# A change to a kernel

A Trainium2 kernel in raw Bass. Each change is traced through the code before it is run; then its result is given, and at the end why.

## The inputs

From the reference program:

~~~python
kernel_name = 'mk_conv_preact_d2_conv_nchw256_r2_909901'
_drawn_inputs = setup_inputs
def setup_inputs(seed: int=0):
    np.random.seed(seed)
    _w = jnp.asarray
    def _rec_inputs():
        import jax
        import jax.numpy as jnp
        _gk = jax.random.key(seed)
        x = -0.000125 + 0.9999 * jax.random.normal(jax.random.fold_in(_gk, 1), (2, 128, 128, 128), jnp.float32)
        return x
    x = _rec_inputs()
    def _L0_conv_setup():
        import jax, jax.numpy as jnp
        import numpy as np
        DIM = 128
        NUM_HEADS = 16
        WS = 8
        key = jax.random.key(seed)
        ks = jax.random.split(key, 6)
        B, C, H, W = (2, DIM, 128, 128)
        std = 1.0 / np.sqrt(C)
        x = jax.random.normal(ks[0], (B, C, H, W), dtype=jnp.float32)
        ac_w = jax.random.normal(ks[1], (C,), dtype=jnp.float32) * std
        ac_b = jax.random.normal(ks[2], (C,), dtype=jnp.float32) * 0.01
        qkv_w = jax.random.normal(ks[3], (3 * C, C), dtype=jnp.float32) * std
        proj_w = jax.random.normal(ks[4], (C, C), dtype=jnp.float32) * std
        proj_b = jax.random.normal(ks[5], (C,), dtype=jnp.float32) * 0.01
        return {'x': x, 'ac_w': ac_w, 'ac_b': ac_b, 'qkv_w': qkv_w, 'proj_w': proj_w, 'proj_b': proj_b}
    _L0_conv_all = _L0_conv_setup()
    _L0_conv_in = {k: v for k, v in _L0_conv_all.items() if k in ('ac_w', 'ac_b', 'qkv_w', 'proj_w', 'proj_b')}
    del _L0_conv_all
    def _L1_conv_setup():
        import jax, jax.numpy as jnp
        import numpy as np
        key = jax.random.key(seed)
        k1, k2, k3 = jax.random.split(key, 3)
        B, C, H, Wd = (16, 128, 56, 56)
        inp = jax.random.normal(k1, (B, C, H, Wd), dtype=jnp.float32)
        W = jax.random.normal(k2, (C, C, 3, 3), dtype=jnp.float32) / np.sqrt(C * 9)
        bias = jax.random.uniform(k3, (C, 1, 1), dtype=jnp.float32)
        return {'inp': inp, 'W': W, 'bias': bias}
    _L1_conv_all = _L1_conv_setup()
    _L1_conv_in = {k: v for k, v in _L1_conv_all.items() if k in ('W', 'bias')}
    del _L1_conv_all
    return {'x': x, 'L0_conv_ac_w': _L0_conv_in['ac_w'], 'L0_conv_ac_b': _L0_conv_in['ac_b'], 'L0_conv_qkv_w': _L0_conv_in['qkv_w'], 'L0_conv_proj_w': _L0_conv_in['proj_w'], 'L0_conv_proj_b': _L0_conv_in['proj_b'], 'L1_conv_W': _L1_conv_in['W'], 'L1_conv_bias': _L1_conv_in['bias']}
def setup_inputs(seed=0):
    import zlib
    import numpy as np
    out = dict(_drawn_inputs(seed))
    spreads = {}
    factors = {'L0_conv_ac_b': 40.345, 'L0_conv_proj_b': 5.661}
    for name, (base, spread) in spreads.items():
        noise = np.random.default_rng([zlib.crc32(name.encode()), seed]).standard_normal(out[name].shape)
        drawn = base * np.exp(spread * noise) if base else spread * noise
        out[name] = jnp.asarray(drawn.astype(out[name].dtype))
    for name, factor in factors.items():
        out[name] = (out[name] * factor).astype(out[name].dtype)
    return out
~~~

## The kernel

This version passes the check below. Parts that the changes do not touch are left out, as marked.

~~~python
from contextlib import ExitStack
import concourse.bass as bass
from concourse import mybir
F32 = mybir.dt.float32
F16 = mybir.dt.float16
ALU = mybir.AluOpType
ACT = mybir.ActivationFunctionType
AX = mybir.AxisListType
P = 128
BATCH = 2
C = 128
SIDE = 128
PIX = SIDE * SIDE
HEADS, HD, WS = 16, 8, 8
WIN = WS * WS
GROUPS, GC = 32, 4
EPS = 1e-5
UW = 8
UT = UW * WIN
UCOL = UW * WS
ACROSS = SIDE // UCOL
UNITS = PIX // UT
HR, HG, HJ = 2, 4, 2
# ... lines 24 to 28 left out
HP = HEADS // 2
VC = 4 * HD
HALF = 256
BUFS = 3
# ... lines 33 to 39 left out
CROWS = 8
CUNITS = SIDE // CROWS
XROWS = CROWS + 1
RING = 2 * CROWS + 2
OUTS = 2
WIDE = SIDE + 2
TAPS = 9
PLANES = 4
ROW_TAPS = 3
MATS = PLANES * ROW_TAPS
# ... lines 50 to 52 left out
SEAM_G = UNITS + 4
SIDE_T = 26
def build(nc, x, ac_w, ac_b, qkv_w, proj_w, proj_b, conv_w, conv_b, out):
    stackd = nc.dram_tensor("stack_scratch", [BUFS, 2, P, PARTS, UT], F16, kind="Internal").ap()
    ctx = ExitStack()
    with ctx:
        def sb(name, shape, dt=F32):
            return ctx.enter_context(nc.sbuf_tensor(name, shape, dt))
        img = sb("img", [P, SIDE, SIDE])
        k_pl = sb("k_pl", [P, BUFS, HG, UT], F16)
        q_bd = sb("q_bd", [P, BUFS, HR, HG, HJ, UT], F16)
        v_ext = sb("v_ext", [P, BUFS, UW, HP // HJ, HJ + 1, VC // 2])
# ... lines 65 to 69 left out
        pw = sb("pw", [P, P])
        c_hi = sb("c_hi", [P, MATS, P], F16)
        c_lo = sb("c_lo", [P, MATS, P], F16)
# ... lines 73 to 75 left out
        vecs = sb("vecs", [P, 4])
        st = sb("st", [P, UNITS, 6])
        side_st = sb("side_st", [P, UNITS, 6])
# ... lines 79 to 81 left out
        ws = sb("ws", [P, 9])
# ... lines 83 to 90 left out
        guess = [part(4096 + HALF * h, HALF) for h in range(2)]
        o_n = part(4608, 512)
        res = part(5120, 512)
        quot = [part(5632 + 2 * HALF * h, 2 * HALF) for h in range(2)]
        scaled = [quot[h][:, 0:HALF] for h in range(2)]
        near = [quot[h][:, HALF:2 * HALF] for h in range(2)]
        ahead = [part(6656 + e * 1024, 1024) for e in range(2)]
        cx = part(8960, XROWS * WIDE).rearrange("p (r c) -> p r c", r=XROWS)
        plane = [part(i * XROWS * (SIDE // 2), XROWS * (SIDE // 2)).rearrange("p (r c) -> p r c", r=XROWS) for i in range(PLANES)]
# ... lines 100 to 105 stand in the diff
        mixed = part(3200, 2 * ROW_TAPS * C).rearrange("p (m k i) -> p m k i", m=2, k=ROW_TAPS)
        outer = part(5632, ROW_TAPS * C).rearrange("p (k i) -> p k i", k=ROW_TAPS)
        middle = part(6016, ROW_TAPS * C).rearrange("p (k i) -> p k i", k=ROW_TAPS)
        ones = work[0:2, 512:512 + P]
        ps = ctx.enter_context(nc.psum_tensor("ps", [P, 8, 512], F32))
        S_B, ST_B, PV_B, GA, GB = 0, 2, 4, 6, 7
# ... lines 112 to 114 left out
        def sem(name, per=1):
            s = ctx.enter_context(nc.semaphore(name))
            names[name] = (s, per)
            return s
        aff_done = sem("aff_done"); gpre_done = sem("gpre_done"); g32_done = sem("g32_done")
        g_hi_done = sem("g_hi_done"); g_lo_done = sem("g_lo_done")
        q_done = sem("q_done"); k_done = sem("k_done"); v_done = sem("v_done")
        q_hi_done = sem("q_hi_done"); q_lo_done = sem("q_lo_done")
        k_hi_done = sem("k_hi_done"); k_lo_done = sem("k_lo_done")
        v_out = sem("v_out", 4)
        q_sent = sem("q_sent", 32); k_sent = sem("k_sent", 32)
        q_in = sem("q_in", 64); k_in = sem("k_in", 32)
        s_done = sem("s_done", 4); max_done = sem("max_done", 4)
        mt_done = sem("mt_done"); m_hi_done = sem("m_hi_done"); m_lo_done = sem("m_lo_done")
# ... lines 129 to 135 stand in the diff
        x_hi_done = sem("x_hi_done", PLANES); x_lo_done = sem("x_lo_done", PLANES); carried = sem("carried")
        conv_done = sem("conv_done", PLANES); base_out = sem("base_out", 2); ends_out = sem("ends_out"); sums_out = sem("sums_out")
        cadd_done = sem("cadd_done", 2)
        out_done = [sem(f"out_done{e}", 16) for e in range(2)]; next_in = sem("next_in", 16); side_in = [sem(f"side_in{e}", 16) for e in range(2)]; side_done = sem("side_done", 2)
        w_in = sem("w_in"); x_in = [sem(f"x_in{i}") for i in range(LOADS)]
        pool_set = sem("pool_set"); pe_step = sem("pe_step"); act_step = sem("act_step")
        dve_step = sem("dve_step"); coef_ready = sem("coef_ready"); pads_zero = sem("pads_zero")
        aggr_done = sem("aggr_done"); gmean_done = sem("gmean_done"); dev_done = sem("dev_done")
        gvar_done = sem("gvar_done"); log_done = sem("log_done"); root_done = sem("root_done"); side_read = sem("side_read")
        amax_done = sem("amax_done"); diag_done = sem("diag_done"); scaled_done = sem("scaled_done"); mixed_done = sem("mixed_done"); weights_done = sem("weights_done")
        COUNTED = [n for n in names if n not in (
            "w_in pool_set pe_step act_step dve_step coef_ready pads_zero "
            "amax_done diag_done scaled_done aggr_done gmean_done dev_done gvar_done log_done root_done side_read weights_done mixed_done".split()) and not n.startswith("x_in")]
        def after(eng, s, unit, k=None):
            name = next(n for n, (h, _) in names.items() if h is s)
            per = names[name][1]
            eng.wait_ge(s, unit * per + (AHEAD * per + (per if k is None else k)))
        def pixels(u):
            return (u // ACROSS) * WS, (u % ACROSS) * UCOL
# ... lines 155 to 162 left out
        def side_strip(k):
            return (k + 2) % CUNITS
        block = ctx.enter_context(nc.Block())
        def iterations(b, one, late=None, at=0):
            for i in range(0 if b else -FIRST, UNITS + LAST):
                if i == at and late:
                    late()
                def live(lead):
                    d = i + lead
                    return 0 <= d < (UNITS if b or i >= UNITS else BATCH * UNITS)
                one(i, (i + b * UNITS) % BUFS, live)
        def conv_units(one):
            for t in range(CUNITS):
                one(t, t == 0, t == CUNITS - 1)
        def carries(b, t):
            return b * (CUNITS // 2 - 1) + (t - 1) // 2
        def ring_rows(t):
            at = CROWS * (t % 2)
            return slice(at + (1 if t == 0 else 2), at + RING - CROWS)
# ... lines 182 to 185 left out
        def outputs(buf, s):
            return buf.rearrange("p r (c e) -> p (r c) e", e=2)[:, :, s]
        def halves(buf):
            return buf.rearrange("p r (c e) -> p e (r c)", e=2)
        def v_heads(c, e):
            return ps[64 * e:64 * e + 64, GA, :].rearrange("p (a c k j d) -> p a c k j d", a=PAIRS, c=2, j=HJ, d=HD)[:, :, c, :, :, :]
        def v_columns(c, e, buf):
            return v_ext[64 * c:64 * c + 64, buf, e:UW:2, :, 0:HJ + 1:HJ, HD * c:HD * c + HD]
        A_SLOPE, A_OFF, A_MEAN, C_SLOPE, C_OFF, C_MINUS = 0, 1, 2, 3, 4, 5
        S_QKV, S_CONV, R_QKV, R_CONV, R_EXP, R_RES, R_MINUS, R_EPS = 0, 1, 2, 3, 4, 5, 6, 8
        @block.sync
        def _(sp):
            sp.dma_start(raw_qkv, qkv_w.rearrange("(t d) c -> d t c", t=3)).then_inc(w_in, 16)
            for c in range(2):
                sp.dma_start(raw_proj.rearrange("o (a j c d) -> o a j c d", j=HJ, c=2, d=HD)[:, :, :, c, :],
                             proj_w.rearrange("o (a c j d) -> o a c j d", c=2, j=HJ, d=HD)[:, :, c, :, :]).then_inc(w_in, 16)
            sp.dma_start(raw_conv, conv_w.rearrange("o i h w -> o i (h w)")).then_inc(w_in, 16)
            for i, v in enumerate((ac_w, ac_b, proj_b)):
                sp.dma_start(vecs[:, i:i + 1], v.rearrange("(c a) -> c a", a=1)).then_inc(w_in, 16)
            sp.dma_start(vecs[:, 3:4], conv_b.rearrange("c a b -> c (a b)")).then_inc(w_in, 16)
            rows = SIDE // LOADS
            for i in range(LOADS):
                sp.dma_start(img[:, rows * i:rows * i + rows, :], x[0, :, rows * i:rows * i + rows, :]).then_inc(x_in[i], 16)
            sp.wait_ge(pool_set, 9)
            for b in range(BATCH):
                def write(which, d, md, lo, sent):
                    after(sp, lo, d)
                    to = stackd[md, which]
                    sp.dma_start(to[:, 0:2, :], qk[:, 2 * which:2 * which + 2, :]).then_inc(sent, 16)
                    sp.dma_start(to[:, 2, :], qk[:, 1 + which, :]).then_inc(sent, 16)
                def queries_in(d, md):
                    after(sp, q_sent, d)
                    after(sp, st_done, d - BUFS)
                    after(sp, q_in, d - 1)
                    q_rows = stackd[md, 0].rearrange("(r g j d) s t -> r j (d s) g t", r=HR, g=HG, j=HJ)
                    for r in range(HR):
                        for j in range(HJ):
                            at = 64 * r + HROWS * j
                            sp.dma_start(q_bd[at:at + HROWS, md, r, :, j, :], q_rows[r, j]).then_inc(q_in, 16)
                def keys_in(d, md):
                    after(sp, k_sent, d)
                    after(sp, st_done, d - BUFS)
                    after(sp, k_in, d - 1)
                    k_rows = stackd[md, 1].rearrange("(r g a) s t -> r (a s) g t", r=HR, g=HG)
                    for r in range(HR):
                        sp.dma_start(k_pl[64 * r:64 * r + ROWS, md, :, :], k_rows[r]).then_inc(k_in, 16)
                def maxima(d, md):
                    after(sp, m_lo_done, d)
                    after(sp, st_done, d - BUFS)
                    for r in range(HR):
                        for k in range(2):
                            at = 64 * r + ROWS + k
                            sp.dma_start(q_bd[at:at + 1, md, r, :, :, :].rearrange("o g j (a t) -> o (g j a) t", a=PAIRS),
                                         m_pair[32 * r:32 * r + 32, k, :]).then_inc(m_in, 16)
                def one(i, m, live):
                    n = i + b * UNITS
                    for k in side_halves(i - 1) if b == 0 else ():
                        if k % 2 and k // 2 + 2 < CUNITS:
# ... lines 244 to 247 left out
                    if n != UNITS - 1:
                        onward(n, live)
                def onward(n, live):
                    if live(2):
                        maxima(n + 2, slot(n + 2))
                    if live(4):
                        after(sp, q_in, n + 1)
                        write(0, n + 4, slot(n + 4), q_lo_done, q_sent)
                        after(sp, k_in, n + 1)
                        write(1, n + 4, slot(n + 4), k_lo_done, k_sent)
                def side_load(k):
                    after(sp, side_done, k - 2)
                    row = side_strip(k) * CROWS
                    sp.dma_start(ahead[k % 2].rearrange("p (r c) -> p r c", r=CROWS),
                                 x[1, :, row:row + CROWS, :]).then_inc(side_in[k % 2], 16)
                def refill(t):
                    after(sp, out_done[t % 2], t // 2)
                    after(sp, next_in, t - 1)
                    sp.dma_start(img[:, t * CROWS:t * CROWS + CROWS, :],
                                 x[1, :, t * CROWS:t * CROWS + CROWS, :]).then_inc(next_in, 16)
                if b == 0:
                    side_load(0)
                    side_load(1)
                else:
                    onward(UNITS - 1, lambda lead: True)
                iterations(b, one, late=(lambda: refill(CUNITS - 1)) if b else None, at=2)
                def conv_one(t, top, bottom):
                    n = t + b * CUNITS
                    more = b + 1 < BATCH
                    after(sp, cadd_done, n)
                    after(sp, out_done[n % 2], n // 2 - 1)
                    sp.dma_start(out[b, :, t * CROWS:t * CROWS + CROWS, :], img[:, t * CROWS:t * CROWS + CROWS, :]).then_inc(out_done[n % 2], 16)
                    if more and t:
                        refill(t - 1)
                conv_units(conv_one)
            for e in range(2):
                after(sp, out_done[e], BATCH * CUNITS // 2 - 1)
        @block.gpsimd
        def _(pool):
# ... lines 287 to 310 left out
            g.memset(v_ext[:, :, :, :, :, :], 0.0).then_inc(pool_set, 1)
# ... lines 312 to 319 left out
            for b in range(BATCH):
                def quotient(d, h):
                    after(pool, quot_out, d, h + 1)
                    after(pool, proj_done, d - 1)
                    g.tensor_scalar(near[h], near[h], -2.0, None, ALU.add).then_inc(less_done, 1)
                    after(pool, less_done, d, h + 1)
                    g.tensor_tensor(o_n[:, HALF * h:HALF * h + HALF], near[h], scaled[h], ALU.mult).then_inc(o_done, 1)
                def weak_part(d):
                    after(pool, g_hi_done, d)
# ... lines 329 to 339 stand in the diff
                        g.tensor_tensor(here, here, res.rearrange("p (r c) -> p r c", r=WS), ALU.add).then_inc(x1_done, 1)
                    if live(-1):
                        quotient(n - 1, 0)
                iterations(b, one)
                def residual(t, n):
                    c = c_out[n % OUTS].rearrange("p r (c e) -> p (r c) e", e=2)
                    x1 = img[:, t * CROWS:t * CROWS + CROWS, :].rearrange("p r (c e) -> p (r c) e", e=2)
                    after(pool, sums_out, n)
                    if t + 3 < CUNITS:
                        after(pool, planes_done, n + 3, 2)
                    g.tensor_tensor(x1[:, :, 0], c[:, :, 0], x1[:, :, 0], ALU.add).then_inc(cadd_done, 1)
                    if t + 3 < CUNITS:
                        after(pool, planes_done, n + 3, 4)
                    g.tensor_tensor(x1[:, :, 1], x1[:, :, 1], c[:, :, 1], ALU.subtract).then_inc(cadd_done, 1)
# ... lines 354 to 360 stand in the diff
            a = nc.scalar
            for n in COUNTED:
                s, per = names[n]
                act.sem_inc(s, AHEAD * per)
            act.preload_act_table_set("natural_log_exp_and_others")
            def root(k, column, bank):
                act.wait_ge(gvar_done, k + 1)
                a.activation(sc[:, column + 5:column + 6], ps[:, bank + 1, 0:1], ACT.Ln, bias=ws[:, R_EPS:R_EPS + 1]).then_inc(log_done, 1)
# ... lines 369 to 373 left out
            a.copy(pw[:, :], ps[:, 1, 0:P]).then_inc(act_step, 1)
            for b in range(BATCH):
                if b == 0:
                    root(0, 0, NORM)
                def exps(d, p):
# ... lines 379 to 381 left out
                    a.activation(probs[h][:, p % 2, :], ps[:, ST_B:ST_B + 2, :].rearrange("p w t -> p (w t)"), ACT.Exp,
                                 scale=ws[:, R_EXP:R_EXP + 1]).then_inc(exp_done, 1)
                def guesses(d, h):
                    after(act, pv_done, d, 2 * h + 2)
                    after(act, quot_out, d - 1, h + 1)
                    a.activation(guess[h], ps[:, PV_B + h, HALF:2 * HALF], ACT.Ln).then_inc(ln_done, 1)
# ... lines 388 to 393 left out
                def strong_keys(d):
                    after(act, k_done, d)
                    after(act, k_sent, d - 1)
                    a.copy(qk[:, 2, :], ps[:, GB, :]).then_inc(k_hi_done, 1)
# ... lines 398 to 408 left out
                def strong_weights():
                    for j in range(MATS // 4):
                        act.wait_ge(pe_step, 5 + j)
                        a.copy(c_hi[:, 4 * j:4 * j + 4, :], ps[:, 2 + j, :].rearrange("p (t d) -> p t d", d=P)).then_inc(act_step, 1)
                def one(i, m, live):
                    n = i + b * UNITS
                    if live(-1):
# ... lines 416 to 422 stand in the diff
                                     ps[:, GB, :].rearrange("p (n y x) -> p n y x", y=WS, n=UW), ACT.Identity,
                                     scale=ws[:, R_RES:R_RES + 1], bias=vecs[:, 2:3]).then_inc(res_done, 1)
                    if live(-1):
                        guesses(n - 1, 1)
# ... lines 427 to 442 left out
                    if live(0):
                        exps(n, 2)
                        guesses(n, 0)
                iterations(b, one, late=None if b else strong_weights, at=W_AT + 2)
# ... lines 447 to 455 stand in the diff
                    def normed(t, n):
                        after(act, planes_done, n - 1)
                        last = XROWS - (1 if t == CUNITS - 1 else 0)
                        r = slice(new_rows(t).start, last)
                        a.activation(cx[:, r, 1:1 + SIDE], img[:, t * CROWS + r.start:t * CROWS + r.stop, :],
                                     ACT.Identity, scale=cf[:, C_SLOPE:C_SLOPE + 1], bias=cf[:, C_OFF:C_OFF + 1]).then_inc(cx_done, 1)
                    def high(i, t, n):
                        after(act, planes_done, n, i + 1)
                        if t % 2 == 0:
                            after(act, conv_done, n - 1, i + 1)
                        elif t > 1:
                            after(act, carried, carries(b, t - 2))
                        a.copy(x_hi[:, i, ring_rows(t), :], plane[i][:, new_rows(t), :]).then_inc(x_hi_done, 1)
                    if top:
                        act.wait_ge(coef_ready, 7 + b)
                        normed(t, n)
                        for i in range(PLANES):
                            high(i, t, n)
                        normed(t + 1, n + 1)
                    if not top:
                        bases(n - 1)
                    if not bottom:
                        for i in range(PLANES):
                            high(i, t + 1, n + 1)
                    if t + 2 < CUNITS:
                        normed(t + 2, n + 2)
                    if bottom:
# ... lines 483 to 485 left out
        def _(dve):
            v = nc.vector
            chain = [0]
            def link(ins):
                chain[0] += 1
                ins.then_inc(dve_step, 1)
                dve.wait_ge(dve_step, chain[0])
# ... lines 493 to 496 left out
            link(v.tensor_reduce(am[0:2, 2:3], ps[0:2, 0, 0:P], AX.X, ALU.max))
            dve.wait_ge(pool_set, 5)
            v.tensor_scalar(am[0:2, 4:6], ident[0:2, 0:2], am[0:2, 2:3], None, ALU.mult).then_inc(diag_done, 1)
            dve.wait_ge(pe_step, 2)
            link(v.tensor_scalar(am[:, 6:8], ps[:, 0, 0:2], TINY, None, ALU.max))
            link(v.reciprocal(ws[:, 6:8], am[:, 6:8]))
            for col, src, f in ((S_QKV, ws[:, 6:7], QKV_SCALE), (S_CONV, ws[:, 7:8], CONV_SCALE),
                                (R_QKV, am[:, 6:7], 1.0 / QKV_SCALE), (R_CONV, am[:, 7:8], 1.0 / CONV_SCALE)):
                link(v.tensor_scalar(ws[:, col:col + 1], src, f, None, ALU.mult))
            link(v.tensor_scalar(ws[:, 5:6], ws[:, R_QKV:R_QKV + 1], HD ** -0.5, None, ALU.mult))
            link(v.tensor_tensor(ws[:, R_EXP:R_EXP + 1], ws[:, 5:6], ws[:, R_QKV:R_QKV + 1], ALU.mult))
            link(v.tensor_scalar(ws[:, R_RES:R_RES + 1], ws[:, R_QKV:R_QKV + 1], -1.0, None, ALU.mult))
            v.tensor_scalar(raw_qkv, raw_qkv, ws[:, S_QKV:S_QKV + 1], None, ALU.mult).then_inc(scaled_done, 1)
            v.memset(ws[:, R_EPS:R_EPS + 1], EPS)
            v.tensor_scalar(cf[:, C_MINUS:C_MINUS + 1], vecs[:, 3:4], -1.0, None, ALU.mult)
            link(v.tensor_scalar(ws[:, R_MINUS:R_MINUS + 1], ws[:, R_CONV:R_CONV + 1], -1.0, None, ALU.mult))
            def weights():
                taps = [raw_conv[:, :, k:TAPS:3].rearrange("p i k -> p k i") for k in range(3)]
                link(v.tensor_scalar(raw_conv, raw_conv, ws[:, S_CONV:S_CONV + 1], None, ALU.mult))
                v.tensor_scalar(middle, taps[1], 0.5, None, ALU.mult)
                link(v.tensor_tensor(outer, taps[0], taps[2], ALU.add))
                for e, op in enumerate((ALU.add, ALU.subtract)):
                    v.scalar_tensor_tensor(out=mixed[:, e, :, :], in0=outer, scalar=0.5, in1=middle, op0=ALU.mult,
                                           op1=op).then_inc(mixed_done, 1)
            def weak_weights():
                for j in range(MATS // 4):
                    dve.wait_ge(act_step, 3 + j)
                    v.tensor_tensor(c_lo[:, 4 * j:4 * j + 4, :], ps[:, 2 + j, :].rearrange("p (t d) -> p t d", d=P),
                                    c_hi[:, 4 * j:4 * j + 4, :], ALU.subtract).then_inc(weights_done, 1)
            flat = img[:, :, :].rearrange("p r c -> p (r c)")
            for i in range(UNITS):
                if i == 2:
                    dve.wait_ge(act_step, 1)
                    link(v.tensor_tensor(w_lo[:, :, :], ps[:, 0, 0:3 * P].rearrange("p (t d) -> p t d", d=P), w_hi[:, :, :], ALU.subtract))
                dve.wait_ge(x_in[i * LOADS // UNITS], 16)
                stats = v.bn_stats(st[:, i, :], flat[:, i * UT:(i + 1) * UT])
            link(stats)
            def gather(column, stats):
                v.bn_aggr(sc[:, column:column + 2], stats[:, :, :].rearrange("p u s -> p (u s)")).then_inc(aggr_done, 1)
            def spread(k, column, bank):
                mean, var, gm, dev, t0 = (sc[:, column + j:column + j + 1] for j in (0, 1, 2, 3, 7))
                dve.wait_ge(gmean_done, k + 1)
                link(v.tensor_tensor(t0, mean, ps[:, bank, 0:1], ALU.subtract))
                v.scalar_tensor_tensor(out=dev, in0=t0, scalar=t0, in1=var, op0=ALU.mult, op1=ALU.add).then_inc(dev_done, 1)
                link(v.tensor_copy(gm, ps[:, bank, 0:1]))
                return gm
            def slope_of(k, column, gv, slope):
                r, t0, t1 = (sc[:, column + j:column + j + 1] for j in (6, 7, 8))
                dve.wait_ge(root_done, k + 1)
                link(v.tensor_tensor(t0, r, r, ALU.mult))
                link(v.scalar_tensor_tensor(out=t1, in0=gv, scalar=EPS, in1=t0, op0=ALU.add, op1=ALU.mult))
                link(v.tensor_scalar(t0, t1, -0.5, 1.5, ALU.mult, ALU.add))
                link(v.tensor_tensor(slope, r, t0, ALU.mult))
            def affine(k, column, gv):
                gm, r, t0, t1 = (sc[:, column + j:column + j + 1] for j in (2, 9, 7, 8))
                slope_of(k, column, gv, r)
                link(v.tensor_tensor(t0, r, vecs[:, 0:1], ALU.mult))
                v.tensor_copy(cf[:, A_MEAN:A_MEAN + 1], gm).then_inc(coef_ready, 1)
                link(v.scalar_tensor_tensor(out=t1, in0=t0, scalar=gm, in1=vecs[:, 1:2], op0=ALU.mult, op1=ALU.subtract))
                v.tensor_tensor(cf[:, A_SLOPE:A_SLOPE + 1], t0, r, ALU.mult).then_inc(coef_ready, 1)
                v.tensor_scalar(cf[:, A_OFF:A_OFF + 1], t1, r, -1.0, ALU.mult, ALU.mult).then_inc(coef_ready, 1)
            for b in range(BATCH):
# ... lines 559 to 563 left out
                pixel_order = gated[:, 0, :].rearrange("p (y c) -> p y c", y=WS)
                def image_part(d):
                    row, col = pixels(d % UNITS)
                    if UNITS <= d < SEAM_G:
                        return ahead[row // CROWS].rearrange("p (r c) -> p r c", r=CROWS)[:, :, col:col + UCOL]
                    return img[:, row:row + WS, col:col + UCOL]
                def sloped(d):
                    if d >= SEAM_G:
                        after(dve, next_in, (d - UNITS) // ACROSS)
                    after(dve, g32_done, d - 1)
                    v.tensor_scalar(pixel_order, image_part(d), cf[:, A_SLOPE:A_SLOPE + 1], cf[:, A_OFF:A_OFF + 1],
                                    ALU.mult, ALU.add).then_inc(aff_done, 1)
                def multiplied(d):
                    after(dve, aff_done, d)
                    v.scalar_tensor_tensor(out=pixel_order, in0=image_part(d), scalar=cf[:, A_MEAN:A_MEAN + 1], in1=pixel_order,
                                           op0=ALU.subtract, op1=ALU.mult).then_inc(gpre_done, 1)
                def clamped(d):
                    after(dve, gpre_done, d)
                    after(dve, g_lo_done, d - 1)
                    v.tensor_scalar(gated[:, 1, :].rearrange("p (n y x) -> p y n x", n=UW, y=WS),
                                    gated[:, 0, :].rearrange("p (y n x) -> p y n x", n=UW, y=WS),
                                    0.0, G_MAX, ALU.max, ALU.min).then_inc(g32_done, 1)
                def weak_queries(d):
                    after(dve, q_hi_done, d)
                    v.tensor_tensor(qk[:, 0, :], ps[:, GA, :], qk[:, 1, :], ALU.subtract).then_inc(q_lo_done, 1)
                def weak_keys(d):
                    after(dve, k_hi_done, d)
                    v.tensor_tensor(qk[:, 3, :], ps[:, GB, :], qk[:, 2, :], ALU.subtract).then_inc(k_lo_done, 1)
                def scale(d, h):
                    after(dve, guess_done, d, h + 1)
# ... lines 594 to 599 stand in the diff
                def row_max(d, p):
                    after(dve, s_done, d, p + 1)
                    if p == 0:
                        after(dve, mt_done, d - 1)
                    v.tensor_reduce(m_all[:, 0, :, p],
                                    ps[:, S_B:S_B + 2, :].rearrange("p r (a k) -> p (r a) k", k=WIN), AX.X,
                                    ALU.max).then_inc(max_done, 1)
                def one(i, m, live):
                    n = i + b * UNITS
                    if b == 0 and i == W_AT + 3:
                        weak_weights()
                    if live(5) and n + 5 != SEAM_G:
                        sloped(n + 5)
                    if live(1):
# ... lines 614 to 619 stand in the diff
                        row_max(n + 1, 3)
                    if n == SIDE_T:
                        dve.wait_ge(log_done, 2)
                        link(v.tensor_copy(sc[:, SIDE_SC + 4:SIDE_SC + 5], ps[:, SIDE_NORM + 1, 0:1]))
                        v.tensor_copy(sc[:, SIDE_SC + 3:SIDE_SC + 4], sc[:, SIDE_SC + 4:SIDE_SC + 5]).then_inc(side_read, 1)
                    if live(5) and n + 5 != SEAM_G:
                        multiplied(n + 5)
                    if live(1):
                        after(dve, m_hi_done, n + 1)
                        v.scalar_tensor_tensor(out=m_pair[:, 1, :], in0=ps[0:PAIRS * HEADS, M_B, 0:P], scalar=1.0 / PAIR_MAX,
                                               in1=m_pair[:, 0, :], op0=ALU.mult, op1=ALU.subtract).then_inc(m_lo_done, 1)
                    if live(3):
                        weak_queries(n + 3)
                        weak_keys(n + 3)
# ... lines 634 to 639 stand in the diff
                                   img[:, bass.ds(row, WS), bass.ds(col, UCOL)]).then_inc(bn_done, 1)
                    if live(5) and n + 5 != SEAM_G:
                        clamped(n + 5)
                    if live(0):
                        scale(n, 0)
# ... lines 645 to 649 left out
                    if n == SIDE_T - 1:
                        after(dve, side_done, CUNITS - 1)
# ... lines 652 to 656 left out
                after(dve, bn_done, (b + 1) * UNITS - 1)
# ... lines 658 to 661 left out
                v.tensor_scalar(cf[:, C_OFF:C_OFF + 1], gm, slope, -1.0, ALU.mult, ALU.mult).then_inc(coef_ready, 1)
                dve.wait_ge(coef_ready, 7 + b)
                for side in (0, WIDE - 1):
                    v.memset(cx[:, :, side:side + 1], 0.0).then_inc(pads_zero, 1)
                v.memset(x_both[:, :, :, 0, :].rearrange("p k i c -> p (k i) c"), 0.0).then_inc(pads_zero, 1)
                dve.wait_ge(pads_zero, 4 * b + 3)
                def ends(n):
# ... lines 669 to 680 stand in the diff
                    ends(n)
                    middle_sums(n)
                def conv_one(t, top, bottom):
                    n = t + b * CUNITS
                    def plane_of(i, t, n):
                        after(dve, cx_done, n)
                        after(dve, x_lo_done, n - 1, i + 1)
                        if t == CUNITS - 1 and i == 0:
# ... lines 689 to 691 left out
                        l, r, op = ((0, 2, ALU.subtract), (1, 2, ALU.add), (2, 1, ALU.subtract), (1, 3, ALU.subtract))[i]
                        v.tensor_tensor(plane[i][:, new_rows(t), :], column(t, l), column(t, r), op).then_inc(planes_done, 1)
                    def low(i, t, n):
                        after(dve, x_hi_done, n, i + 1)
                        v.tensor_tensor(x_lo[:, i, ring_rows(t), :], plane[i][:, new_rows(t), :], x_hi[:, i, ring_rows(t), :],
                                        ALU.subtract).then_inc(x_lo_done, 1)
                    def carry(n):
                        after(dve, conv_done, n - 1)
                        after(dve, x_lo_done, n)
# ... lines 701 to 703 left out
                    more = b + 1 < BATCH
                    if top:
                        plane_of(0, t, n)
                        plane_of(1, t, n)
                        for i in range(PLANES):
# ... lines 709 to 711 left out
                    if not bottom:
                        plane_of(0, t + 1, n + 1)
                        plane_of(1, t + 1, n + 1)
                    if not top:
                        ends(n - 1)
                    if t % 2 and not bottom:
                        carry(n)
                    if not bottom:
# ... lines 720 to 723 left out
                    if not top:
                        middle_sums(n - 1)
                    if not bottom:
                        low(2, t + 1, n + 1)
# ... lines 728 to 733 stand in the diff
                        clamped(SEAM_G)
                conv_units(conv_one)
        @block.tensor
        def _(pe):
            t_ = nc.tensor
            pe.wait_ge(pool_set, 7)
            pe.wait_ge(amax_done, 2)
            t_.transpose(ps[0:2, 0, 0:P], am[:, 0:2], ident[:, :]).then_inc(pe_step, 1)
            pe.wait_ge(diag_done, 1)
            t_.matmul(ps[:, 0, 0:2], ones[:, :], am[0:2, 4:6], start=True, stop=True).then_inc(pe_step, 1)
            pe.wait_ge(scaled_done, 1)
            for k in range(3):
                mm = t_.transpose(ps[:, 0, k * P:(k + 1) * P], raw_qkv[:, k, :], ident[:, :])
            mm.then_inc(pe_step, 1)
            mm = t_.transpose(ps[:, 1, 0:P], raw_proj, ident[:, :])
            mm.then_inc(pe_step, 1)
            def turned_weights():
                pe.wait_ge(mixed_done, 2)
                for q in range(MATS):
                    i, k = divmod(q, ROW_TAPS)
                    src = mixed[:, i - 1, k, :] if i in (1, 2) else raw_conv[:, :, 3 * k + (0 if i == 0 else 2)]
                    mm = t_.transpose(ps[:, 2 + q // 4, (q % 4) * P:(q % 4 + 1) * P], src, ident[:, :])
                    if q % 4 == 3:
                        mm.then_inc(pe_step, 1)
            def norm_mean(k, column=0, bank=NORM):
                pe.wait_ge(aggr_done, k + 1)
                t_.matmul(ps[:, bank, 0:1], share[:, :], sc[:, column:column + 1], start=True, stop=True).then_inc(gmean_done, 1)
            def norm_variance(k, column=0, bank=NORM):
                pe.wait_ge(dev_done, k + 1)
                t_.matmul(ps[:, bank + 1, 0:1], share[:, :], sc[:, column + 3:column + 4], start=True, stop=True).then_inc(gvar_done, 1)
            def three(o, lhs_hi, lhs_lo, rhs_hi, rhs_lo, first=True, last=True):
                t_.matmul(o, lhs_hi, rhs_hi, start=first, stop=False)
                t_.matmul(o, lhs_lo, rhs_hi, start=False, stop=False)
                return t_.matmul(o, lhs_hi, rhs_lo, start=False, stop=last)
# ... lines 768 to 770 left out
            for b in range(BATCH):
                def project(which, bank, md, event):
                    three(ps[:, bank, :], w_hi[:, which, :], w_lo[:, which, :],
                          g_hi[:, md, :], g_lo[:, md, :]).then_inc(event, 1)
                def v_rows(md):
                    r_hi, r_lo = (r[:, 2, :].rearrange("p (k c x) -> p c k x", c=2, x=HJ * HD) for r in (w_hi, w_lo))
                    for a in range(PAIRS):
                        tok = slice(a * P, a * P + P)
                        l_hi, l_lo = g_hi[:, md, tok], g_lo[:, md, tok]
                        for k, (lhs, rhs) in enumerate(((l_hi, r_hi), (l_lo, r_hi), (l_hi, r_lo))):
                            mm = t_.matmul(ps[:, GA, tok], lhs, rhs, start=(k == 0), stop=(k == 2))
                    mm.then_inc(v_done, 1)
                def scores(d, md, p):
                    after(pe, max_done, d, p)
                    for g in range(HG):
                        for j in range(HJ):
                            for w in range(EACH):
                                tok = slice((EACH * p + w) * WIN, (EACH * p + w + 1) * WIN)
                                at = g * P + j * WIN
                                for r in range(HR):
                                    rows = slice(64 * r, 64 * r + ROWS)
                                    mm = t_.matmul(ps[64 * w:64 * w + 64, S_B + r, at:at + WIN],
                                                   q_bd[rows, md, r, g, j, tok], k_pl[rows, md, g, tok],
                                                   start=True, stop=True)
                    mm.then_inc(s_done, 1)
                def scores_t(d, md, p):
# ... lines 797 to 799 left out
                    for w in range(EACH):
                        tok = slice((EACH * p + w) * WIN, (EACH * p + w + 1) * WIN)
                        for g in range(HG):
                            a, c = g // 2, g % 2
                            mm = t_.matmul(ps[64 * c:64 * c + 64, ST_B + w, a * 256:a * 256 + 256],
                                           k_pl[:, md, g, tok], q_bd[:, md, :, g, :, tok],
                                           start=True, stop=True)
                    mm.then_inc(st_done, 1)
                def weigh(d, md, p):
# ... lines 809 to 815 left out
                    for w in range(EACH):
                        at = (p % 2) * P + w * WIN
                        for j in range(HJ):
                            for k, col in strips:
                                col += 512 * w + WIN * j
                                mm = t_.matmul(ps[32 * k:32 * k + 32, PV_B + h, at:at + WIN],
# ... lines 822 to 824 left out
                    if p % 2:
                        for j in range(HJ):
                            for k, col in strips:
                                col += WIN * j
                                mm = t_.matmul(ps[32 * k:32 * k + 32, PV_B + h, HALF:2 * HALF], adds[:, j, :], sums_of(h, col),
                                               start=(j == 0), stop=(j == HJ - 1))
                    mm.then_inc(pv_done, 1)
                def sums_of(h, col):
                    return probs[h].rearrange("p s (w x) -> p (s w) x", w=EACH)[:, :, col:col + WIN]
                def one(i, m, live):
                    n = i + b * UNITS
                    if b and i == 0:
                        after(pe, sums_out, b * CUNITS - 2)
# ... lines 838 to 841 left out
                    elif live(0):
# ... lines 843 to 846 left out
                    if b and i == 0:
                        after(pe, sums_out, b * CUNITS - 1)
# ... lines 849 to 851 left out
                    if live(3):
                        if live(-2):
                            after(pe, res_done, n - 2)
# ... lines 855 to 857 left out
                        project(1, GB, (m + 3) % BUFS, k_done)
# ... lines 859 to 876 left out
                    if live(1):
                        if live(-1):
                            after(pe, quot_out, n - 1)
# ... lines 880 to 882 left out
                        t_.transpose(ps[:, M_B, 0:P], m_all[:, :, :, :].rearrange("p e h a -> p (e h a)"),
# ... lines 884 to 893 left out
                        if live(1):
                            after(pe, m_lo_done, n + 1)
                        weigh(n, m, 2)
                    if live(-1):
                        if live(3):
# ... lines 899 to 906 stand in the diff
                norm_mean(2 + b)
                norm_variance(2 + b)
                def conv_one(t, top, bottom):
# ... lines 910 to 915 stand in the diff
                        after(pe, (ends_out, base_out, sums_out, ends_out)[i], n - 2)
                        for k in range(ROW_TAPS):
                            q = i * ROW_TAPS + k
                            rows = slice(CROWS * (t % 2) + k, CROWS * (t % 2) + k + CROWS)
                            mm = three(ps[:, bank, :], c_hi[:, q, :], c_lo[:, q, :], x_hi[:, i, rows, :], x_lo[:, i, rows, :],
                                       first=(k == 0), last=(k == ROW_TAPS - 1))
                        mm.then_inc(conv_done, 1)
# ... lines 923 to 942 left out
~~~

## The check

Each version is built for the chip and then run in the instruction-level simulator with its race detector on. The run must end, and the outputs must be finite and agree with the reference within bounds. A version can fail by a data race, a semaphore race, a deadlock, NaN or inf, wrong values, a read of memory that it has not written, or a refusal by the build. The simulator fills memory that was never written with NaN and refuses most reads of bytes that still belong to an earlier tile. The race detector takes semaphore waits and drains, with what follows from them, as order. Queue order serves between TensorE's matmuls and transposes, except in the row-tile case below; on another engine it does not order a compute instruction's write after an earlier compute instruction's read, whatever the distance. It also counts as data races, when nothing orders them, two engines on one PSUM bank and 32-partition quadrant, reads included; two matmuls from different row tiles of one tiling mode into one bank and quadrant; and two Pool instructions in which different Q7 cores both read or both write the same 16 partitions, the cores being counted from each operand's start partition. A wait on an engine's compute instruction covers its earlier compute instructions. Most reads of SBUF or PSUM bytes last written under another tensor's name are refused, padding included.

## Change 1, to the kernel above

~~~diff
--- before.py
+++ after.py
@@ -100,6 +100,9 @@
         x_both = part(2304, PLANES * RING * (SIDE // 2)).bitcast(F16).rearrange("p (k i r c) -> p k i r c", k=2, i=PLANES, r=RING)
         x_hi, x_lo = x_both[:, 0, :, :, :], x_both[:, 1, :, :, :]
         c_out = [part(6912 + i * 1024, 1024).rearrange("p (r c) -> p r c", r=CROWS) for i in range(OUTS)]
+        c_last = v_ext[:, :, :, :, :, :].rearrange("p b n k s y -> p (b n k s y)")[:, 0:1024].rearrange("p (r c) -> p r c", r=CROWS)
+        def result(n):
+            return c_last if n == BATCH * CUNITS - 1 else c_out[n % OUTS]
         raw_qkv = part(0, 384).rearrange("p (t c) -> p t c", t=3)
         raw_proj = part(384, 128)
         raw_conv = part(2048, C * TAPS).rearrange("p (i k) -> p i k", k=TAPS)
@@ -129,7 +132,7 @@
         m_in = sem("m_in", 64)
         st_done = sem("st_done", 4); exp_done = sem("exp_done", 4); pv_done = sem("pv_done", 4)
         ln_done = sem("ln_done", 2); guess_done = sem("guess_done", 2)
-        quot_out = sem("quot_out", 2); less_done = sem("less_done", 2); o_done = sem("o_done", 2)
+        quot_out = sem("quot_out", 2); less_done = sem("less_done", 2); o_done = sem("o_done", 2); last_o_done = sem("last_o_done")
         proj_done = sem("proj_done"); res_done = sem("res_done"); x1_done = sem("x1_done")
         bn_done = sem("bn_done")
         cx_done = sem("cx_done"); planes_done = sem("planes_done", PLANES)
@@ -329,11 +332,14 @@
                     g.tensor_tensor(g_lo[:, slot(d), :], gated[:, 1, :], g_hi[:, slot(d), :], ALU.subtract).then_inc(g_lo_done, 1)
                 def one(i, m, live):
                     n = i + b * UNITS
-                    if live(-2):
+                    if live(-2) and i - 2 != UNITS - 1:
                         quotient(n - 2, 1)
+                    elif live(-2):
+                        pool.sem_inc(less_done, 1)
+                        pool.sem_inc(o_done, 1)
                     if live(3) and n + 3 != SEAM_G - 1:
                         weak_part(n + 3)
-                    if live(-3):
+                    if live(-3) and i - 3 != UNITS - 1:
                         row, col = pixels(i - 3)
                         here = img[:, bass.ds(row, WS), bass.ds(col, UCOL)]
                         after(pool, res_done, n - 3)
@@ -354,7 +360,8 @@
                 def conv_one(t, top, bottom):
                     if top and b + 1 < BATCH:
                         weak_part(SEAM_G - 1)
-                    residual(t, t + b * CUNITS)
+                    if b + 1 < BATCH or not bottom:
+                        residual(t, t + b * CUNITS)
                 conv_units(conv_one)
         @block.scalar
         def _(act):
@@ -416,7 +423,12 @@
                         exps(n - 1, 3)
                     if live(4):
                         strong_part(n + 4)
-                    if live(-2):
+                    if live(-2) and i - 2 == UNITS - 1:
+                        row, col = pixels(UNITS - 1)
+                        here = img[:, row:row + WS, col:col + UCOL]
+                        after(act, gpre_done, n - 2)
+                        a.activation(here, here, ACT.Identity, bias=vecs[:, 2:3]).then_inc(res_done, 1)
+                    elif live(-2):
                         after(act, proj_done, n - 2)
                         after(act, x1_done, n - 3)
                         a.activation(res.rearrange("p (y n x) -> p n y x", y=WS, n=UW),
@@ -447,9 +459,10 @@
                 root(2 + b, 0, NORM)
                 def bases(n):
                     after(act, conv_done, n, 2)
-                    after(act, cadd_done, n - OUTS)
+                    if n < BATCH * CUNITS - 1:
+                        after(act, cadd_done, n - OUTS)
                     for e, (col, bias) in enumerate(((R_CONV, vecs[:, 3:4]), (R_MINUS, cf[:, C_MINUS:C_MINUS + 1]))):
-                        a.activation(outputs(c_out[n % OUTS], e), ps[:, PLANES * (n % 2) + 1, :], ACT.Identity,
+                        a.activation(outputs(result(n), e), ps[:, PLANES * (n % 2) + 1, :], ACT.Identity,
                                      scale=ws[:, col:col + 1], bias=bias).then_inc(base_out, 1)
                 def conv_one(t, top, bottom):
                     n = t + b * CUNITS
@@ -594,6 +607,18 @@
                     after(dve, o_done, d - 1, h + 1)
                     v.tensor_tensor(quot[h].rearrange("p (s t) -> p s t", s=2), ps[:, PV_B + h, :].rearrange("p (s t) -> p s t", s=2),
                                     guess[h].unsqueeze(1).broadcast_to([P, 2, HALF]), ALU.mult).then_inc(quot_out, 1)
+                def last_quotient(d):
+                    after(dve, proj_done, d - 1)
+                    after(dve, quot_out, d)
+                    link(v.tensor_scalar(near[1], near[1], -2.0, None, ALU.add))
+                    v.tensor_tensor(o_n[:, HALF:2 * HALF], near[1], scaled[1], ALU.mult).then_inc(last_o_done, 1)
+                def last_residual(d):
+                    row, col = pixels(UNITS - 1)
+                    here = img[:, row:row + WS, col:col + UCOL]
+                    after(dve, res_done, d)
+                    after(dve, proj_done, d)
+                    v.scalar_tensor_tensor(out=here, in0=ps[:, GB, :].rearrange("p (y c) -> p y c", y=WS),
+                                           scalar=ws[:, R_RES:R_RES + 1], in1=here, op0=ALU.mult, op1=ALU.add).then_inc(x1_done, 1)
                 def side_half(k):
                     after(dve, side_in[(k // 2) % 2], k // 4)
                     v.bn_stats(side_st[:, k, :], ahead[(k // 2) % 2][:, 512 * (k % 2):512 * (k % 2) + 512]).then_inc(side_done, 1)
@@ -614,6 +639,8 @@
                         row_max(n + 1, 2)
                     if live(-1):
                         scale(n - 1, 1)
+                        if i - 1 == UNITS - 1:
+                            last_quotient(n - 1)
                     if n == SIDE_T:
                         spread(1, SIDE_SC, SIDE_NORM)
                     if live(1):
@@ -634,6 +661,8 @@
                     if live(2):
                         row_max(n + 2, 0)
                     if live(-3):
+                        if i - 3 == UNITS - 1:
+                            last_residual(n - 3)
                         row, col = pixels(i - 3)
                         after(dve, x1_done, n - 3)
                         v.bn_stats(st[:, i - 3, :],
@@ -669,12 +698,12 @@
                     bank = PLANES * (n % 2)
                     after(dve, base_out, n)
                     after(dve, conv_done, n)
-                    c = halves(c_out[n % OUTS])
+                    c = halves(result(n))
                     v.scalar_tensor_tensor(out=c, in0=ps[:, bank:bank + PLANES:PLANES - 1, :], scalar=ws[:, R_CONV:R_CONV + 1], in1=c,
                                            op0=ALU.mult, op1=ALU.add).then_inc(ends_out, 1)
                 def middle_sums(n):
                     after(dve, ends_out, n)
-                    c = halves(c_out[n % OUTS])
+                    c = halves(result(n))
                     v.scalar_tensor_tensor(out=c, in0=ps[:, PLANES * (n % 2) + 2, :].unsqueeze(1).broadcast_to([P, 2, 512]),
                                            scalar=ws[:, R_CONV:R_CONV + 1], in1=c, op0=ALU.mult, op1=ALU.add).then_inc(sums_out, 1)
                 def sums(n):
@@ -728,6 +757,12 @@
                         low(3, t + 1, n + 1)
                     if bottom:
                         sums(n)
+                        if not more:
+                            after(dve, sums_out, n)
+                            c = result(n).rearrange("p r (c e) -> p r c e", e=2)
+                            x1 = img[:, t * CROWS:t * CROWS + CROWS, :].rearrange("p r (c e) -> p r c e", e=2)
+                            for e, op in enumerate((ALU.add, ALU.subtract)):
+                                v.tensor_tensor(x1[:, :, :, e], x1[:, :, :, e], c[:, :, :, e], op).then_inc(cadd_done, 1)
                     if more and t == 8:
                         sloped(SEAM_G)
                         multiplied(SEAM_G)
@@ -899,8 +934,18 @@
                             after(pe, k_lo_done, n + 3)
                         else:
                             after(pe, res_done, n - 2)
-                        after(pe, o_done, n - 1)
-                        t_.matmul(ps[:, GB, :], pw[:, :], o_n, start=True, stop=True).then_inc(proj_done, 1)
+                        if i == UNITS:
+                            for h in range(2):
+                                if h == 0:
+                                    after(pe, o_done, n - 1, 1)
+                                else:
+                                    after(pe, last_o_done, b)
+                                to = ps[:, GB, :].rearrange("p (y n x) -> p n y x", y=WS, n=UW)[:, UW // 2 * h:UW // 2 * h + UW // 2]
+                                mm = t_.matmul(to, pw[:, :], o_n[:, HALF * h:HALF * h + HALF], start=True, stop=True)
+                            mm.then_inc(proj_done, 1)
+                        else:
+                            after(pe, o_done, n - 1)
+                            t_.matmul(ps[:, GB, :], pw[:, :], o_n, start=True, stop=True).then_inc(proj_done, 1)
                     if live(2):
                         scores(n + 2, (m + 2) % BUFS, 1)
                 iterations(b, one, late=None if b else turned_weights, at=W_AT + 2)
@@ -910,6 +955,19 @@
                     n = t + b * CUNITS
                     for i in range(PLANES):
                         bank = PLANES * (n % 2) + i
+                        if top:
+                            after(pe, x_hi_done, n, i + 1)
+                            after(pe, (ends_out, base_out, sums_out, ends_out)[i], n - 2)
+                            for k in range(2 * ROW_TAPS):
+                                c = (c_hi, c_lo)[k // ROW_TAPS]
+                                t_.matmul(ps[:, bank, :], c[:, i * ROW_TAPS + k % ROW_TAPS, :],
+                                          x_hi[:, i, k % ROW_TAPS:k % ROW_TAPS + CROWS, :], start=(k == 0), stop=False)
+                            after(pe, x_lo_done, n, i + 1)
+                            for k in range(ROW_TAPS):
+                                mm = t_.matmul(ps[:, bank, :], c_hi[:, i * ROW_TAPS + k, :], x_lo[:, i, k:k + CROWS, :],
+                                               start=False, stop=(k == ROW_TAPS - 1))
+                            mm.then_inc(conv_done, 1)
+                            continue
                         after(pe, x_lo_done, n, i + 1)
                         if i == 0 and t and t % 2 == 0:
                             after(pe, carried, carries(b, t - 1))
~~~

### Trace

1. Hunks in order.
 - `c_last`: a view of the first 1024 floats of `v_ext`; `result(n)` selects it for n = 31 + 32 = 63.
 - New semaphore `last_o_done`, per 1, counted.
 - Pool: `quotient(31,1)` of each batch becomes two `sem_inc`s (`less_done`, `o_done`); the residual of unit 31 leaves Pool; the last `residual` (n = 63) leaves Pool.
 - ACT: for unit 31 the `res` pass becomes an in-place bias add on `img`; `bases(63)` loses its `cadd_done` wait and writes `result(n)`.
 - DVE: `last_quotient`, `last_residual`, calls to both, `result(n)` in `ends` and `middle_sums`, and the final add into `img` with two `cadd_done` increments.
 - PE: the projection of unit 31 in two halves into bank `GB`, permuted; the top conv step reordered into x_hi passes, then x_lo passes.

2. `c_last` shape and bytes. `v_ext` is [P, 3, 8, 4, 3, 16] in F32, 4608 floats per partition, and [0:1024] lies inside it. The view is [P, 8, 128], so `halves` merges r and c at step 2 with 512 elements. Are earlier accesses ordered? `bases(63)` waits `after(act, conv_done, n, 2)`. Matmuls complete in program order, so the batch-1 `weigh` reads of `v_ext` are finished, and those followed the `v_columns` writes. The name stays `v_ext`, and ACT writes both parities before DVE reads through `base_out`. Closed by the `conv_done` wait.

3. `last_quotient(31)` at i = 32. `after(dve, proj_done, 30)` clears the matmul that read `o_n`, and `after(dve, quot_out, 31)` clears both `scale` writes. The in-place step on `near[1]` is followed by a `link` wait, then `o_n[:, HALF:2*HALF]` is written with `last_o_done`. Is there a cycle? `proj_done` for unit 30 needs `o_done` 30, which needs Pool `quotient(30,1)` at i = 32, which needs `quot_out` 30 from DVE's i = 31. It advances. `last_o_done` is counted, so ACT's opening `sem_inc` gives it `AHEAD`, matching `after(pe, last_o_done, b)`. A later `scale` overwrites `quot[1]` only after DVE has waited `proj_done` 31 in `last_residual`, which follows PE's `last_o_done` wait.

4. The Pool stand-in. At i = 32 the last Pool work is `quotient(31, 0)`: it increments `less_done`, waits for it, then issues `g.tensor_tensor(o_n[...], ...)` with `.then_inc(o_done, 1)`. At i = 33 the first lines are `pool.sem_inc(less_done, 1)` and `pool.sem_inc(o_done, 1)`. No Pool wait on `o_done` lies between. The `less_done` increment is ordered, since Pool waited for the earlier one.

5. Can the `o_done` increment land early? Leaving the `AHEAD` offset aside, 62 units' worth of halves are counted before unit 31: the value is 62, the tensor_tensor makes 63, and the `sem_inc` makes 64. PE waits `after(pe, o_done, n - 1, 1)`, that is 63, and then reads `o_n[:, 0:HALF]`. A `sem_inc` carries no operand and belongs to the sequencer. The Trainium skill's page on PSUM says that a sequencer instruction waits only for earlier ones to be dispatched, not completed, so an increment on one is not a completion signal. The `sem_inc` can therefore bring 62 to 63 while the tensor_tensor still writes `o_n`. The wait for 63 can be met by either increment. This depends on how the simulator orders a bare `sem_inc` on its queue, so it is held as probable.

6. Unit 31's residual. ACT adds `vecs[:, 2:3]` to `here` after `gpre_done` 31, so both DVE reads of that image part are done. `last_residual` waits `res_done` 31 and `proj_done` 31, and computes here + R_RES * ps, with R_RES negative as before; the bias is already in. One PSUM input and one SBUF input are legal on DVE. The permuted output holds pixel order "p (y n x)", and half h covers windows 4h to 4h+3, which matches 256 tokens each. Both matmuls use `start=True`; the second clears bits but not data, and neither accumulates. Closed by the two waits.

7. `x1_done` now has two incrementing engines. Pool increments it for unit 30; DVE increments it for unit 31 at i = 34. Is the order fixed? At i = 33 DVE ran `after(dve, x1_done, n - 3)` for unit 30 before its bn_stats, so DVE's increment follows Pool's. Pool's next increment, for unit 32, is in batch 1 and depends on DVE's later work there. Closed by that wait.

8. Top conv step. PE now reads x_hi after `x_hi_done` alone. The padding row of `x_both` is memset by DVE: is that seen? DVE waits `pads_zero` before `plane_of`, and ACT's `high` waits `planes_done`, so x_hi_done implies it. x_lo is read after `x_lo_done`, with pass order hi·hi, lo·hi, hi·lo in one accumulation started once. The bank waits on n - 2 remain. Closed.

9. The final add on DVE. It waits `sums_out` 63, reads `c_last`, and writes the last eight rows of `img` in place, odd columns subtracted as Pool did. The ACT reads of those rows precede `conv_done` 63. The data side closes, leaving the increments.

10. `cadd_done` counts. Per unit 2; after unit n the value is 2(n+1) above the offset. Pool raises it to 124 by n = 61 and to 126 by n = 62. DVE now adds the two for n = 63. SP waits `after(sp, cadd_done, n)`: 126 for n = 62, then 128. Does DVE's pair follow Pool's pair for 62? DVE's path is `middle_sums(62)`, then `ends(63)` on `base_out` 63 and `conv_done` 63, `middle_sums(63)`, then the adds.

11. Following those waits back: `base_out` 63 comes from `bases(63)`, whose `cadd_done` wait was removed by `if n < BATCH * CUNITS - 1`; ACT's previous one, in `bases(62)`, covers unit 60 only. `conv_done` 63 comes from PE, which waits `sums_out`, `ends_out` and `base_out` of unit 61 and x_lo_done. None of these involves Pool's `residual(62)`, which itself waits only `sums_out` 62 since t + 3 is past the end. Even with the removed wait, only unit 61 would be covered.

12. So with Pool at 124, DVE's two increments can bring the count to 126. SP's wait for unit 62 then passes and the DMA of rows 240 to 247 in batch order (t = 30) reads `img` while Pool is writing it. The wait for 126 can be met by different engines' increments, and nothing orders DVE's increments after Pool's or after SP's wait. Timing may normally put Pool first, but the detector takes waits and drains as order, not timing.

13. Weighing. The riskiest data moves (`c_last`, `o_n`, bank `GB`, x_hi) close on printed waits, and no cycle appears. The unordered count on `cadd_done` exists on the wait graph of every schedule; the `o_done` `sem_inc` is met earlier and is of the same kind, if the simulator lets a bare increment pass unfinished Pool work. The data overlap in step 12 is a consequence of the ambiguous wait. The forecast is a semaphore race, with a data race report as the lesser alternative.

Verdict before the run: it fails with a semaphore race (chance of passing: 10 in 100).

### Result

The version failed with a semaphore race.

~~~text
SemaphoreRace: PE (I-18949) waits for semaphore $130 o_done >= 79, which can be met by Pool (I-2390) (incremented it to 79) and also by Pool (I-2392) (incremented it to 80): on hardware the wait may pass after either.
~~~

## Trying a fix

Step 5 found it: PE's wait for 79 is 16 plus 31 * 2 + 1, and Pool's bare `sem_inc` of `o_done` is unordered against the last tensor_tensor. Pool must await that count first. Steps 10 to 12 found the like slip on `cadd_done`, mended too.

~~~diff
--- before.py
+++ after.py
@@ -337,4 +337,5 @@
                     elif live(-2):
                         pool.sem_inc(less_done, 1)
+                        after(pool, o_done, n - 2, 1)
                         pool.sem_inc(o_done, 1)
                     if live(3) and n + 3 != SEAM_G - 1:
@@ -760,4 +761,5 @@
                         if not more:
                             after(dve, sums_out, n)
+                            after(dve, cadd_done, n - 1)
                             c = result(n).rearrange("p r (c e) -> p r c e", e=2)
                             x1 = img[:, t * CROWS:t * CROWS + CROWS, :].rearrange("p r (c e) -> p r c e", e=2)
~~~

Pool's bare increment now follows the 79 that PE counts, and DVE's last adds follow Pool's pair for unit 62, so neither extra increment can stand in for a counted one. Both new waits need only work that does not depend on the waiting engine's next step, so no cycle appears. The main risk is another fault that the first hid, such as one around `last_residual` or bank `GB`, where lines are left out. Chance of passing: 80 in 100.

The patched version passed the check.

The run confirms the `o_done` repair under the detector; the patched version was not run on a chip. It cures that race: Pool's extra increment waits for its own multiply's count, and PE still starts on the first half. The `cadd_done` wait was not tested alone. "DVE's last adds follow Pool's pair for unit 62" is false: `CUNITS` is 16, so it is unit 30. DVE's last adds no longer overlap `residual` of that unit.

## Why change 1 failed

The deciding rule is in the message: a wait must not be open to two increments that nothing orders. Before the change PE waited once, `after(pe, o_done, n - 1)`, for both halves, and each came from a multiply on Pool. The Trainium skill's PSUM page says a sequencer-only semaphore op waits for dispatch, not completion, so a chip could multiply by stale `o_n` as well.

The trace in hindsight. The forecast was right, and step 5 decided it. It left open whether the simulator lets a bare `sem_inc` pass unfinished Pool work; the message settles that the pair is refused. Step 5 is false in "62 units' worth of halves": 31 units precede, giving 62 halves; its 62, 63 and 64 stand without the offset of 16. Step 13 lists `o_n` among the moves that close, though the wait of step 5 leaves its first half open. The `cadd_done` fault of steps 10 to 12 stands by the printed waits, but its numbers are false: `CUNITS` is 128 // 8 = 16, so the last conv unit is n = 31, not the 63 that step 1 sets and steps 2 and 9 to 12 carry on. Without the offset, 60 plus 2 meets the wait for 62, and the DMA at risk is that of t = 14, rows 112 to 119. No run reported this fault. The patched version closes it with `after(dve, cadd_done, n - 1)`, which holds DVE's pair until Pool's pair for unit 30 is counted.

To carry over. When a wait for a whole count is split into a partial one and a bare `sem_inc` replaces the other producer, check that the `sem_inc` itself waits for the increments that the partial wait counts, or on something that follows that wait, or, where those increments come from its own engine's compute, stands behind an explicit drain of that engine. An increment moved to another engine needs the same check.
